# A change to a kernel

A Trainium2 kernel in raw Bass. Each change is traced through the code before it is run; then its result is given, and at the end why.

## The inputs

From the reference program:

~~~python
kernel_name = 'mk_gnn_preln_d4_gnn_r8_64db58'
~~~

The reference program's inputs, by name, type and shape:

~~~text
x: float32 [12500, 128]
src: int32 [200000]
dst: int32 [200000]
edge_weight: float32 [200000]
node_vec1: float32 [12500, 1]
L0_gnn_W1: float32 [128, 256]
L0_gnn_b1: float32 [256]
L0_gnn_W2: float32 [256, 128]
L0_gnn_b2: float32 [128]
L1_gnn_W: float32 [128, 128]
L1_gnn_b: float32 [128]
L2_gnn_W: float32 [128, 128]
L2_gnn_b: float32 [128]
L3_gnn_Wf: float32 [256, 1]
L3_gnn_bf: float32 [1]
L3_gnn_f_gamma: float32 [1]
L3_gnn_f_beta: float32 [1]
L3_gnn_Wg: float32 [4, 256, 32]
L3_gnn_bg: float32 [4, 32]
L3_gnn_g_gamma: float32 [4, 32]
L3_gnn_g_beta: float32 [4, 32]
L3_gnn_n_gamma: float32 [128]
L3_gnn_n_beta: float32 [128]
~~~

## The kernel

This version passes the check below. Parts that the changes do not touch are left out, as marked.

~~~python
from contextlib import ExitStack
import concourse.bass as bass
import concourse.mybir as mybir
P = 128
F = 128
GT = 8
SLOTS = 4 * GT
READY_STEP = 4
RGROUPS = 8
LEAD = 4
Z_RGROUPS = 4
Z_LEAD = 2
# ... lines 13 to 18 stand in the diff
ACW = F + 2
ZW = ACW + 1
Z_BANKS = 6
GRAM_LAG = 3
PSLOTS = 4
# ... lines 24 to 29 left out
class Steps:
    def __init__(self, eng, sem, start, per_round):
        self.eng, self.sem, self.start, self.n, self.per_round = eng, sem, start, 0, per_round
    def __call__(self, ins):
        self.n += 1
        ins.then_inc(self.sem, 1)
        self.eng.wait_ge(self.sem, self.start + self.n)
    def end(self):
        assert self.n == self.per_round, self.n
def gnn_kernel(nc, x, src, dst, edge_weight, node_vec1, L0_W1, L0_b1, L0_W2, L0_b2, L1_W, L1_b, L2_W, L2_b,
               Wf, bf, f_gamma, f_beta, Wg, bg, g_gamma, g_beta, n_gamma, n_beta, out):
    f32, i32, i16, u16 = mybir.dt.float32, mybir.dt.int32, mybir.dt.int16, mybir.dt.uint16
    ALU, ACT, AX = mybir.AluOpType, mybir.ActivationFunctionType, mybir.AxisListType
# ... lines 43 to 47 left out
    NW = -(-N // P)
    NT = -(-E // P)
    ROUNDS = -(-(NT + NW) // BODY)
    NI = ROUNDS * BODY
    HALVES = 2 * ROUNDS
# ... lines 53 to 58 left out
    NTAB = NI + BODY
    CHUNKS = NW // CW
    assert CHUNKS * CW == NW and NI % P == 0 and TILES >= TROWS >= NT
    IG = NI // P
# ... lines 63 to 68 stand in the diff
    PITCH = 1 << 13
    assert RSLOTS * F <= PITCH and WSLOTS * F * PITCH <= 1 << 24
    assert GT & (GT - 1) == 0 and SLOTS & (SLOTS - 1) == 0 and TB == IG and NT > (TB - 1) * P
    NPAD = NW * P
# ... lines 73 to 75 left out
    CC = CW * F
    SCW = F + 1
    ctx = ExitStack()
    with ctx:
        def sb(name, shape, dt=f32):
            return ctx.enter_context(nc.sbuf_tensor(name, shape, dt))
        def sem(name):
            return ctx.enter_context(nc.semaphore(name))
# ... lines 84 to 90 left out
        zrows = dram("zrows", [HALVES, P, HALF * F])
        dl_rows = dram("dl_rows", [NTAB, P])
        xs = sb("xs", [P, NW, F])
        acc = sb("acc", [P, NW + 1, ACW])
        acc_flat = acc[:].rearrange("p w f -> p (w f)")
        rows_buf = sb("rows_buf", [P, SLOTS * (ACW + ZW)])
        ring_flat = rows_buf[:, 0:SLOTS * ACW]
        ring = ring_flat.rearrange("p (u f) -> p u f", f=ACW)
        zbuf_flat = rows_buf[:, SLOTS * ACW:SLOTS * (ACW + ZW)]
        zbuf = zbuf_flat.rearrange("p (h u f) -> p h u f", h=2, f=ZW)
        wide_ring = rows_buf[:, 0:RSLOTS * F].rearrange("p (u f) -> p u f", f=F)
        onehot = sb("onehot", [P, BODY, P])
        work_flat = sb("work", [P, 2 * HALF * P])
        work = work_flat[:, 0:4 * CC].rearrange("p (a c) -> p a c", a=4)
        dl_tab = sb("dl_tab", [P, NTAB])
        ew_tab = sb("ew_tab", [P, NTAB])
        tile_cols = sb("tile_cols", [P, NW + NI])
        weight_tab = tile_cols[:, 0:NI]
        idx_tab = tile_cols[:, NW:NW + NI].bitcast(i32).rearrange("p (b e) -> p b e", e=P)
        ident = sb("ident", [P, P])
        ones = sb("ones", [P, P])
        zero_row = sb("zero_row", [1, 512])
        iota_col = sb("iota_col", [P, P])
# ... lines 114 to 120 left out
        w1 = sb("w1", [P, HID])
        w2 = sb("w2", [P, HM, F])
        w_l1 = sb("w_l1", [P, F])
        w_l2 = sb("w_l2", [P, F])
# ... lines 125 to 136 stand in the diff
        small = sb("small", [P, 14, NW + 1])
        stats = sb("stats", [P, CW, 6])
        mv = sb("mv", [P, 2, CW, 2])
        sc16 = sb("sc16", [P, 8, HALF])
        psum = ctx.enter_context(nc.psum_tensor("psum", [P, 8, 512], f32))
        bank = [psum[:, b, :] for b in range(8)]
        sums_flat, weights_flat = (psum[:, b:b + ACC_BANKS, :].rearrange("p b f -> p (b f)") for b in (0, ACC_BANKS))
        psum_slots = psum[:].rearrange("p b (k f) -> p (b k) f", f=F)
        s_onehot = sem("onehot_built")
        s_prod = sem("product_done")
        s_added = sem("product_added")
        s_tick = sem("tick")
        def dyn(ap, start, n):
            return ap[:, bass.ds(start, n)]
# ... lines 151 to 156 left out
        def over_w(ap, n=CW):
            return ap.unsqueeze(1).to_broadcast([P, n, F])
# ... lines 159 to 180 left out
        def gate(eng, *waits):
            after(eng, *waits)
            eng.sem_inc(s_tick, 1)
# ... lines 184 to 186 left out
        found_in = [sem(f"found{h}") for h in range(2)]
        got_in = [[sem(f"got_{k}{h}") for h in range(2)] for k in ("dst", "weight")]
        s_lastb, s_lastc, s_dve, s_cnt, s_pe, s_wrows = (sem(n) for n in (
            "last_wide", "last_kept", "setup_dve", "rooted", "setup_pe", "weights_copied"))
        s_cmp, s_idx, s_conv, s_low, s_in, s_ptr, s_item = (sem(n) for n in (
            "tiles_before", "tile_numbers", "tile_dst_float", "edges_before", "edges_before_summed", "row_pointers", "item_tiles"))
        s_tabs, s_tabt, s_tabk, s_win, s_act = (sem(n) for n in (
            "item_numbers", "item_numbers_transposed", "item_numbers_kept", "item_numbers_in", "setup_act"))
        s_dlrow, s_tr, s_kept, s_dlkept = (sem(n) for n in ("dl_row", "transposed", "weights_kept", "dl_kept"))
        s_dlout = [sem(f"dl_out{h}") for h in range(2)]
        onehot_flat = onehot[:].rearrange("p u f -> p (u f)")
# ... lines 198 to 205 left out
        shift = work[:, 1, 0:P]
        wrap = work[:, 1, P:2 * P]
        first = work[:, 1, 2 * P:3 * P]
        pads = work[:, 1, 3 * P:5 * P]
        tile_cnt, row_ptr, bound, item_id, item_w, item_w128, wplus1 = (small[:, k, :] for k in range(7))
        tile_idx = small[:, 7, 0:2 * CW].bitcast(i32)
# ... lines 212 to 218 stand in the diff
        tile_f = small[:, 7, 2 * CW:2 * CW + IG]
        tile_slot, tile_group = (small[:, 8, k:k + IG].bitcast(i32) for k in (2 * CW, 2 * CW + IG))
        tile_last = small[:, 9, IG:IG + RG]
        item_wi, item_wg = (small[:, 9, IG + RG + k * IG:IG + RG + (k + 1) * IG].bitcast(i32) for k in range(2))
# ... lines 223 to 228 stand in the diff
        tcol = small[:, 13, 0:2].bitcast(i32)
        no_dst = work[0:BODY, 0, 2 * F:3 * F]
        found = ring_flat[:, 0:2 * CC].rearrange("p (b k f) -> p b k f", b=2, f=F)
        found_i = found.bitcast(i32)
# ... lines 233 to 236 left out
        le = work_flat[:, 2 * CC:2 * CC + IG * NW].rearrange("p (g w) -> p g w", g=IG)
# ... lines 238 to 240 left out
        with nc.Block() as block:
# ... lines 242 to 288 left out
            def _(sp):
                sp.wait_ge(s_pad, 3)
                full = (NT - 1) * P
                sp.dma_start(last_i[:, 0:LASTS], dst[0:LASTS * P].rearrange("(t e) -> t e", e=P)[:, P - 1:P].rearrange("t o -> o t")).then_inc(s_last, 16)
                for rows_of, a, pad, s_copied in ((dst_rows, dst, pads.bitcast(i32)[:, P:2 * P], s_rows),
                                                  (ew_rows, edge_weight, pads[:, 0:P], s_wrows)):
                    sp.dma_start(rows_of[0:NT - 1, :], a[0:full].rearrange("(t e) -> t e", e=P)).then_inc(s_copied, 16)
                    sp.dma_start(rows_of[NT - 1:NT, 0:ETAIL], a[full:E].rearrange("(t e) -> t e", t=1)).then_inc(s_copied, 16)
# ... lines 297 to 303 left out
                if NT - 1 > main:
                    sp.dma_start(src_i[0:NT - 1 - main, TB - 1, :], src[main * P:full].rearrange("(t e) -> t e", e=P)).then_inc(s_src, 16)
                else:
                    sp.sem_inc(s_src, 16)
                sp.dma_start(src_i[NT - 1 - main:NT - main, TB - 1, 0:ETAIL], src[full:E].rearrange("(t e) -> t e", t=1)).then_inc(s_src, 16)
                sp.wait_ge(s_tabk, 1)
                for k, (tab, step) in enumerate(((WIN, 1), (SLOT, 1), (READY.bitcast(i16), READY_STEP))):
                    sp.dma_start(tab[:, 0:NI // step], tabs_t[k * IG:(k + 1) * IG, step - 1::step]).then_inc(s_win, 16)
                sp.dma_start(RELEASE[:, 0:RG * P], tabs_t[3 * IG:TABS, :].bitcast(u16)).then_inc(s_win, 16)
                for k in range(2):
# ... lines 314 to 326 stand in the diff
            def _(act):
                act.wait_ge(s_pad, 3)
                loads = [
                    (w1[:], L0_W1), (w2[:], L0_W2.rearrange("(m p) f -> p m f", p=P)),
# ... lines 331 to 344 left out
                for to, of in loads:
                    act.dma_start(to, of).then_inc(s_weights, 16)
# ... lines 347 to 351 left out
                nc.scalar.copy(src_f, src_i).then_inc(s_srcf, 1)
                for k, b in enumerate(range(0, TB, 4)):
                    act.wait_ge(s_srct, k + 1)
                    n = min(4, TB - b)
                    nc.scalar.copy(src_i[:, b:b + n, :], bank[7][:, 0:n * P].rearrange("p (b e) -> p b e", e=P)).then_inc(s_srck, 1)
# ... lines 357 to 359 left out
                def convert(c, h, c2):
                    gate(act, (found_in[h], 16 * CW * c2 + 16 * CW))
                    nc.scalar.copy(found[:, h], found_i[:, h]).then_inc(s_conv, 1)
                skewed(act, (0, convert))
                act.wait_ge(s_dve, SEARCHED + 3)
                nc.scalar.activation(deg_r, deg, ACT.Sqrt).then_inc(s_cnt, 1)
                act.wait_ge(s_tabt, 1)
# ... lines 367 to 372 stand in the diff
                last.then_inc(s_tabk, 1)
                def keep_weights(g, h, _):
                    gate(act, (s_tr, g + 1))
                    nc.scalar.copy(dyn(ew_tab, g * P, P), bank[0][:, 0:P]).then_inc(s_kept, 1)
# ... lines 377 to 380 left out
            def _(dve):
                nc.vector.memset(dl_tab[:, NI:NTAB], -1.0)
                nc.vector.memset(ew_tab[:, NI:NTAB], 0.0)
                nc.vector.memset(no_dst, -1.0).then_inc(s_added, PSLOTS)
# ... lines 385 to 394 left out
                def count_tiles(c, h, _):
                    for k in range(CW):
                        w = c * CW + k
                        gate(dve, (s_cmp, w - 1))
                        nc.vector.tensor_scalar(junk16[(h * CW + k) % 2], last_b, dyn(node_id, w, 1), 0.0, ALU.is_lt, ALU.add,
                                                accum_out=dyn(tile_cnt, w, 1)).then_inc(s_cmp, 1)
                    gate(dve, (s_cmp, c * CW + CW))
                    nc.vector.tensor_scalar(tile_idx[:, h * CW:(h + 1) * CW], dyn(tile_cnt, c * CW, CW), 0.0, None, ALU.add).then_inc(s_idx, 1)
                def count_edges(c, h, _):
                    dve.wait_ge(s_conv, c + 1)
                    nc.vector.tensor_tensor(lower[:, h], found[:, h],
                                            dyn(node_id, c * CW, CW).unsqueeze(2).to_broadcast([P, CW, F]), ALU.is_lt).then_inc(s_low, 1)
                    dve.wait_ge(s_low, c + 1)
                    nc.vector.tensor_reduce(in_tile[:, h * CW:(h + 1) * CW], lower[:, h], AX.X, ALU.add).then_inc(s_in, 1)
                    dve.wait_ge(s_in, c + 1)
                    nc.vector.scalar_tensor_tensor(dyn(row_ptr, c * CW, CW), dyn(tile_cnt, c * CW, CW), float(P),
                                                   in_tile[:, h * CW:(h + 1) * CW], ALU.mult, ALU.add).then_inc(s_ptr, 1)
# ... lines 412 to 417 left out
                step(nc.vector.tensor_tensor(deg, bank[4][:, 0:NW], row_ptr[:, 0:NW], ALU.subtract))
                nc.vector.tensor_scalar(no_edges[:], deg, 0.0, None, ALU.is_equal)
                step(nc.vector.tensor_scalar(deg, deg, 1.0, None, ALU.add))
                step(nc.vector.tensor_tensor(bound[:, 0:NW], bank[5][:, 0:NW], wplus1[:, 0:NW], ALU.add))
# ... lines 422 to 432 stand in the diff
                step(nc.vector.tensor_scalar(tile_group, item_t, GT.bit_length() - 1, None, ALU.arith_shift_right))
                nc.vector.tensor_scalar(slot_at, tile_slot, float(ACW), None, ALU.mult)
                nc.vector.tensor_scalar(ready_at, tile_group, 1.0, None, ALU.add)
# ... lines 436 to 441 stand in the diff
                                             tile_last.unsqueeze(2).to_broadcast([P, RG, NW - 1]), ALU.is_le))
                step(nc.vector.tensor_reduce(release_at, le_g, AX.X, ALU.add))
                step(nc.vector.scalar_tensor_tensor(release_at, release_at, 2.0, tile_last, ALU.add, ALU.add))
                nc.vector.tensor_scalar(release_at, release_at, float(NI), None, ALU.min).then_inc(s_tabs, 1)
                step.end()
                def keep_dl(g, h, _):
                    gate(dve, (s_tr, g + 1))
                    nc.vector.tensor_scalar(dyn(dl_tab, g * P, P), bank[1][:, 0:P], 0.0, None, ALU.add).then_inc(s_dlkept, 1)
# ... lines 450 to 454 left out
                def stage_tiles(g, h, _):
                    after(dve, (s_tr, g - 1))
                    nc.vector.tensor_scalar(tcol[:, h:h + 1], dyn(item_t, g, 1), 0, None, ALU.add).then_inc(s_item, 1)
# ... lines 458 to 462 left out
            def _(pe):
                pe.wait_ge(s_const, 1)
                pe.wait_ge(s_lastc, 1)
                for c in range(0, TROWS, 512):
                    n = min(512, TROWS - c)
                    nc.tensor.matmul(bank[c // 512][:, 0:n], ones[0:1, :], last_f[:, c:c + n], start=True, stop=True).then_inc(s_lastb, 1)
                pe.wait_ge(s_weights, 16 * 17)
                nc.tensor.transpose(bank[6][:, 0:F], wload[:, 0, :], ident[:])
                nc.tensor.transpose(bank[6][:, F:2 * F], wload[:, 1, :], ident[:]).then_inc(s_pe, 1)
# ... lines 472 to 479 left out
                nc.tensor.matmul(bank[4][:, 0:NW], shift, row_ptr[:, 0:NW], start=True, stop=False)
                nc.tensor.matmul(bank[4][:, 0:NW], wrap, row_ptr[:, 1:NW + 1], start=False, stop=True)
                nc.tensor.matmul(bank[5][:, 0:NW], first, tile_cnt[:, 1:NW + 1], start=True, stop=True).then_inc(s_pe, 1)
# ... lines 483 to 489 stand in the diff
                    pe.wait_ge(s_dlrow, g + 1)
                    pe.wait_ge(got_in[1][h], 16 * g2 + 16)
                    nc.tensor.transpose(bank[1][:, 0:P], dl_row[h], ident[:])
                    nc.tensor.transpose(bank[0][:, 0:P], got[h][:, 1, :], ident[:]).then_inc(s_tr, 1)
# ... lines 494 to 498 left out
        class LayerNorm:
            s_stats, s_mv, s_root, s_inv, s_r, s_rb, s_relu = (sem(f"norm_{k}") for k in (
# ... lines 501 to 530 left out
            def done(self, c):
# ... lines 532 to 588 left out
        def table_values(eng, tab, start, n, largest):
            _, vals = nc.values_load_multi_w_load_instructions(
                tab[:, bass.ds(start, n)], engines=[eng.engine], min_val=0, max_val=largest,
                skip_runtime_bounds_check_because="the tables hold numbers of windows, slots and items")
            return vals
        def item_windows(eng, q):
            return table_values(eng, WIN, q * HALF, HALF, NW * ACW)
        def pair_values(eng, tab, q, largest):
            pairs = table_values(eng, tab.bitcast(i32), q * HALF // 2, HALF // 2, largest << 16 | largest)
            return [nc.s_assert_within(half, 0, largest, skip_runtime_bounds_check_because="each half word holds one offset of a table")
                    for p in pairs for half in (p % (1 << 16), p // (1 << 16))]
# ... lines 600 to 610 left out
        def pass_over_edges(no, weighted, count_weights):
            items0 = no * NI
            with nc.Block() as block:
                @block.gpsimd
                def _(pool):
                    gather_tiles(pool, no, table, wide_ring, RGROUPS, F)
                @block.sync
                def _(sp):
                    relay_rows(sp, no, RGROUPS, LEAD, s_prod, items0)
                @block.vector
                def _(dve):
                    for q in range(HALVES):
                        if q >= 2:
                            dve.wait_ge(s_prod, items0 + (q - 1) * HALF)
                        for u in range(HALF):
                            col = q * HALF + u
                            last = nc.vector.tensor_scalar(
                                onehot[:, q % 2 * HALF + u, :], iota_col[:], dl_tab[:, col:col + 1],
                                ew_tab[:, col:col + 1] if weighted else None, ALU.is_equal, ALU.mult if weighted else ALU.bypass)
                        last.then_inc(s_onehot, 1)
                @block.scalar
                def _(act):
                    def fill(g):
                        sums, held = acc_group(g)
                        last = nc.scalar.copy(held, sums)
                        if count_weights:
                            sums, held = weight_group(g)
# ... lines 638 to 642 left out
                    for g in range(GROUPS):
# ... lines 644 to 646 left out
                        sums, held = acc_group(g)
                        last = nc.scalar.copy(sums, held)
                        if count_weights:
                            sums, held = weight_group(g)
# ... lines 651 to 656 left out
                def _(pe):
# ... lines 658 to 660 left out
                    for q in range(HALVES):
# ... lines 662 to 665 left out
                        for u in range(HALF):
# ... lines 667 to 669 left out
                            col = q * HALF + u
                            m = onehot[:, q % 2 * HALF + u, :]
                            held = dyn(sums_flat, plan[u] // PITCH, F)
# ... lines 673 to 682 left out
            def _(dve):
                nc.vector.tensor_tensor(deg_r, dinv[:], is_node[:], ALU.mult).then_inc(s_mask, 1)
                dve.wait_ge(s_mask, 1)
                def variance(c, h, _):
                    dve.sem_inc(s_tick, 1)
                    ln.variance(dve, c, h)
                skewed(dve, (1, lambda c, h, _: ln.factors(dve, c, h)), (0, variance))
            @block.scalar
            def _(act):
                skewed(act, (1, lambda c, h, _: ln.relu(act, c, h)), (0, lambda c, h, _: ln.root(act, c, h)))
            @block.gpsimd
            def _(pool):
                pool.wait_ge(s_b2, 48)
                with pool.Fori(0, CHUNKS) as c:
                    gate(pool, ln.done(c))
                    nc.gpsimd.tensor_tensor(windows(xs, c * CW, CW), windows(xs, c * CW, CW), over_w(wide[:, 0, 0:F]), ALU.add)
            @block.sync
            def _(sp):
                for k, b in enumerate((L0_b2, L1_b, L2_b)):
                    sp.dma_start(wide[:, k, 0:F], b.partition_broadcast(P)).then_inc(s_b2, 16)
                store_tables(sp, 0, ln.done)
                sp.wait_ge(s_b2, 48)
# ... lines 705 to 710 left out
        with nc.Block() as block:
            @block.gpsimd
            def _(pool):
                def scale(c, h, _):
                    gate(pool, (s_tr, c - 1))
                    nc.gpsimd.tensor_tensor(chunk(y[h]), windows(acc, c * CW, CW), over_f(dyn(dinv, c * CW, CW)), ALU.mult).then_inc(s_y, 1)
                skewed(pool, (0, scale))
# ... lines 718 to 734 left out
                def transpose(c, h, _):
                    after(pe, (s_y, c + 1), (s_kept, c))
                    transpose_chunk(y[h], s_tr)
# ... lines 738 to 770 left out
            def _(sp):
                store_tables(sp, 1, lambda c: (s_rows, c + 1))
# ... lines 773 to 776 left out
        with nc.Block() as block:
            @block.vector
            def _(dve):
                def add_conv(c, h, _):
                    gate(dve, (s_y, c + 1))
                    xc = windows(xs, c * CW, CW)
                    nc.vector.tensor_tensor(xc, xc, chunk(y[h]), ALU.add).then_inc(s_x, 1)
                def variance(c, h, _):
                    gate(dve, (s_x, c + 1))
                    ln.variance(dve, c, h)
                skewed(dve, (1, lambda c, h, _: ln.factors(dve, c, h)), (0, add_conv), (0, variance))
                dve.wait_ge(s_tot, CHUNKS + 1)
                nc.vector.tensor_copy(wide[:, 0, 0:F], bank[0][:, 0:F])
            @block.scalar
            def _(act):
                def relu(c, h, c2):
                    after(act, (s_tot, c - 1), (s_stored_of[h], 16 * c2))
                    ln.relu(act, c, h)
                def clear(c, h, _):
                    gate(act, (s_y, c + 1))
                    nc.scalar.copy(windows(acc, c * CW, CW), chunk(zeros))
                act.wait_ge(s_zero, 1)
                skewed(act, (1, relu), (0, clear), (0, lambda c, h, _: ln.root(act, c, h)))
            @block.gpsimd
            def _(pool):
                nc.gpsimd.memset(zeros, 0.0).then_inc(s_zero, 1)
                def scale(c, h, _):
                    gate(pool, (s_x, c - 1))
                    nc.gpsimd.tensor_tensor(chunk(y[h]), windows(acc, c * CW, CW), over_f(dyn(dinv, c * CW, CW)), ALU.mult).then_inc(s_y, 1)
                def add_bias(c, h, _):
                    gate(pool, ln.done(c))
                    nc.gpsimd.tensor_tensor(windows(xs, c * CW, CW), windows(xs, c * CW, CW), over_w(wide[:, 1, 0:F]), ALU.add)
                skewed(pool, (0, scale), (3, add_bias))
# ... lines 810 to 822 left out
            def _(sp):
                def store(c, h, _):
                    gate(sp, ln.done(c))
                    sp.dma_start(node_rows(table, c), chunk(h_out[h])).then_inc(s_stored_of[h], 16)
                skewed(sp, (0, store))
                for h in range(2):
                    sp.wait_ge(s_stored_of[h], 16 * (CHUNKS // 2))
# ... lines 830 to 838 left out
            def _(pool):
                def difference(c, h, _):
                    gate(pool, (s_sq, c - 1), (s_tr, c - 1))
                    nc.gpsimd.tensor_tensor(chunk(y[h]), over_w(wide[:, 0, 0:F]), windows(acc, c * CW, CW), ALU.subtract).then_inc(s_y, 1)
                def add_bias(c, h, _):
                    gate(pool, ln.done(c))
                    nc.gpsimd.tensor_tensor(windows(xs, c * CW, CW), windows(xs, c * CW, CW), over_w(wide[:, 2, 0:F]), ALU.add)
                skewed(pool, (0, difference), (4, add_bias))
# ... lines 847 to 871 left out
            def _(pe):
                def transpose(c, h, _):
                    after(pe, (s_y, c + 1), (s_kept, c))
                    transpose_chunk(y[h], s_tr)
                def linear(c, h, _):
                    after(pe, (s_kept, c + 1), (s_x, c))
                    linear_chunk(y_t[h], w_l1[:], s_lin)
                skewed(pe, (0, transpose), (1, linear))
# ... lines 880 to 893 left out
            def _(sp):
                store_tables(sp, 2, ln.done)
# ... lines 896 to 910 left out
        with nc.Block() as block:
            @block.gpsimd
            def _(pool):
                def scale(c, h, _):
                    gate(pool, (s_tr, c - 1))
                    nc.gpsimd.tensor_tensor(chunk(y[h]), windows(acc, c * CW, CW), over_f(dyn(dinv2, c * CW, CW)), ALU.mult).then_inc(s_y, 1)
                def add_h(c, h, _):
                    gate(pool, ln.done(c))
                    nc.gpsimd.tensor_tensor(windows(xs, c * CW, CW), windows(xs, c * CW, CW), chunk(h_out[h]), ALU.add).then_inc(s_added_h, 1)
                skewed(pool, (0, scale), (3, add_h))
# ... lines 921 to 941 left out
            def _(pe):
                def transpose(c, h, _):
                    after(pe, (s_y, c + 1), (s_kept, c), (s_hkept, c - 3))
                    transpose_chunk(y[h], s_tr)
# ... lines 946 to 948 left out
                def transpose_h(c, h, _):
                    ahead = min(c + 4, CHUNKS) if isinstance(c, int) else c + 4
# ... lines 951 to 981 left out
            def _(sp):
                def store(c, h, _):
                    gate(sp, (s_kept1, c + 1), (s_kept2, c + 1))
                    sp.dma_start(node_rows(ptable, c), pstage[h]).then_inc(s_stored_of[h], 16)
                skewed(sp, (0, store))
                for h in range(2):
                    sp.wait_ge(s_stored_of[h], 16 * CHUNKS)
# ... lines 989 to 993 left out
        items0 = no * NI
# ... lines 995 to 1002 left out
        with nc.Block() as block:
            @block.gpsimd
            def _(pool):
                gather_tiles(pool, no, ptable, ring, Z_RGROUPS, ACW)
            @block.sync
            def _(sp):
                relay_rows(sp, no, Z_RGROUPS, Z_LEAD, s_added, PSLOTS)
# ... lines 1010 to 1043 left out
            def _(pe):
                nc.tensor.matmul(gram, zero_row[:, 0:P], zero_row[:, 0:ZW], start=True, stop=False, skip_group_check=True).then_inc(s_gram0, 1)
                pe.wait_ge(s_ones, 1)
                def multiply(n):
                    h, u = n // HALF % 2, n % HALF
                    pe.wait_ge(s_added, PSLOTS + n + 1)
                    nc.tensor.matmul(gram, zbuf[:, h, u, 0:F], zbuf[:, h, u, :], start=False, stop=n == NI - 1,
                                     skip_group_check=True).then_inc(s_gram, 1)
                for q in range(HALVES):
                    at = pair_values(pe, WIN, q, (NW - 1) * ACW)
# ... lines 1054 to 1066 left out
            def _(act):
# ... lines 1068 to 1085 left out
                act.wait_ge(s_dl, 16 * HALVES)
        s_v, s_root, s_wide, s_silu, s_exp, s_sums = (sem(n) for n in ("bn_steps", "bn_root", "bn_wide", "bn_silu", "bn_exp", "bn_sums"))
# ... lines 1088 to 1092 left out
        with nc.Block() as block:
            @block.vector
            def _(dve):
# ... lines 1096 to 1108 left out
                step(nc.vector.reciprocal(var, var))
                step(nc.vector.tensor_tensor(scale_r, var, rows[:, GAMMA, :], ALU.mult))
                step(nc.vector.tensor_tensor(mean, mean, rows[:, BGF, :], ALU.add))
                step(nc.vector.tensor_tensor(shift_r, rows[:, BGF, :], mean, ALU.subtract))
# ... lines 1113 to 1129 stand in the diff
                nc.scalar.activation(var, var, ACT.Sqrt, bias=eps_ln[0:1, :]).then_inc(s_root, 1)
                act.wait_ge(s_v, 16)
                nc.scalar.activation(score_tab, score_tab, ACT.Silu).then_inc(s_silu, 1)
                act.wait_ge(s_silu, 1)
                nc.scalar.activation(score_tab, score_tab, ACT.Exp).then_inc(s_exp, 1)
            @block.tensor
            def _(pe):
                pe.wait_ge(s_v, 3)
                nc.tensor.matmul(z_stats[0:1, 0:F], z_col, ident[:], start=True, stop=True, skip_group_check=True)
                nc.tensor.matmul(z_stats[0:1, F:SCW], ones[:, 0:1], s_col, start=True, stop=True, skip_group_check=True)
# ... lines 1140 to 1235 stand in the diff
        no_sums = buffers[2][:, 0:F]
        squares = buffers[0:2]
        den, inv = small[:, 0, 0:NW], small[:, 1, 0:NW]
        mean, factor, gamma, beta = (wide[:, k, 0:F] for k in range(4))
        BY_DVE = 4
        with nc.Block() as block:
            @block.vector
            def _(dve):
# ... lines 1244 to 1248 left out
                with dve.Fori(0, CHUNKS) as c:
                    hc = windows(acc, c * CW, CW)
                    nc.vector.tensor_tensor(hc, hc, over_f(dyn(inv, c * CW, CW)), ALU.mult).then_inc(s_h, 1)
# ... lines 1252 to 1254 left out
                with dve.Fori(0, CHUNKS - 1) as c:
                    hc = windows(acc, c * CW, CW)
                    nc.vector.tensor_tensor(hc, hc, over_w(mean), ALU.subtract).then_inc(s_cen, 1)
# ... lines 1258 to 1260 left out
                nc.vector.tensor_scalar(acc[:, NW - 1, 0:F], acc[:, NW - 1, 0:F], is_node[:, NW - 1:NW], None, ALU.mult).then_inc(s_cen, 1)
# ... lines 1262 to 1270 left out
                def scale(c, h, _):
                    dve.sem_inc(s_tick, 1)
                    hc = windows(acc, c * CW, CW)
                    nc.vector.tensor_tensor(hc, hc, over_w(factor), ALU.mult).then_inc(s_scaled, 1)
                def add(c, h, _):
# ... lines 1276 to 1292 left out
            def _(act):
                def square(c, h, _):
                    gate(act, (s_cen, c + 1), (s_tot, CHUNKS + c))
                    nc.scalar.activation(chunk(squares[h]), windows(acc, c * CW, CW), ACT.Square).then_inc(s_sq, 1)
                skewed(act, (0, square))
                act.wait_ge(s_v, 5)
                nc.scalar.activation(factor, factor, ACT.Sqrt, bias=eps_ln[:]).then_inc(s_root, 1)
# ... lines 1300 to 1343 left out
~~~

## The check

Each version is built for the chip and then run in the instruction-level simulator with its race detector on. The run must end, and the outputs must be finite and agree with the reference within bounds. A version can fail by a data race, a semaphore race, a deadlock, NaN or inf, wrong values, a read of memory that it has not written, or a refusal by the build. The simulator fills memory that was never written with NaN and refuses most reads of bytes that still belong to an earlier tile.

## Change 1, to the kernel above

~~~diff
--- before.py
+++ after.py
@@ -13,6 +13,9 @@
 BLOCK = 8
 GROUP = 4
 ACC_BANKS = 4
+M_GROUP = 3
+M_BANKS = 7
+M_LAG = 6
 HALF = 16
 BODY = 2 * HALF
 CW = 7
@@ -63,6 +66,8 @@
     TB = -(-TILES // P)
     RG = -(-TGROUPS // P)
     GROUPS = -(-NW // GROUP)
+    M_GROUPS = NW // M_GROUP + 1
+    assert (NW - 1) // M_GROUP == NW // M_GROUP and (NW + 1) % M_GROUP == 0
     WSLOTS = ACC_BANKS * GROUP
     WAITS = 2 * (HALF // BLOCK)
     SPLIT = -(-IG // 2)
@@ -125,12 +130,14 @@
         w_z = sb("w_z", [P, 2, SCW])
         b1c = sb("b1c", [P, HM])
         score_tab = ew_tab[:, 0:NI]
-        rows_all = sb("rows", [9, max(7 * SCW, NI // 2, SPLIT * P)])
+        rows_all = sb("rows", [10, max(7 * SCW, NI // 2, SPLIT * P)])
         rows = rows_all[0:1, 0:7 * SCW].rearrange("o (a f) -> o a f", f=SCW)
         WIN, SLOT = (rows_all[k:k + 1, :].bitcast(i16) for k in range(1, 3))
-        READY, RELEASE, BOUND = (rows_all[k:k + 1, :].bitcast(u16) for k in range(3, 6))
+        READY, RELEASE = (rows_all[k:k + 1, :].bitcast(u16) for k in range(3, 5))
+        SUM_AT = rows_all[5:6, :].bitcast(i16)
         PLAN = [rows_all[6 + k:7 + k, 0:SPLIT * P].bitcast(i32) for k in range(2)]
         GATES = rows_all[8:9, 0:HALVES * WAITS // 2].bitcast(u16)
+        FULL_AT = rows_all[9:10, :].bitcast(i16)
         BGF, GAMMA, BETA, RT0, RT1, RT2, RT3 = range(7)
         wide = sb("wide", [P, 4, SCW])
         eps_ln = sb("eps_ln", [P, 1])
@@ -212,7 +219,8 @@
         in_tile = small[:, 8, 0:2 * CW]
         item_t = small[:, 9, 0:IG].bitcast(i32)
         TABS = 3 * IG + RG
-        field_at, need_at = (small[:, 10, TABS + k * IG:TABS + (k + 1) * IG] for k in range(2))
+        field_at, need_at, sum_at, full_at = (small[:, 10, TABS + k * IG:TABS + (k + 1) * IG] for k in range(4))
+        full_sevens = small[:, 9, IG + RG + 4 * IG:IG + RG + 5 * IG]
         bound_tab = sb("bound_tab", [1, GROUPS], u16)
         win_at, slot_at, ready_at = (small[:, 10, k * IG:(k + 1) * IG] for k in range(3))
         release_at = small[:, 10, 3 * IG:TABS]
@@ -223,6 +231,8 @@
         tile_rslot, item_slot = (small[:, 9, IG + RG + k * IG:IG + RG + (k + 1) * IG].bitcast(i32) for k in (2, 3))
         tabs_t = zbuf_flat[0:TABS, 2 * TROWS:2 * TROWS + P // 2].bitcast(i16)
         plan_t = onehot_flat[0:IG, 0:P].bitcast(i32)
+        sum_t = onehot_flat[0:IG, 2 * P:3 * P].bitcast(i16)
+        full_t = onehot_flat[0:IG, 3 * P:4 * P].bitcast(i16)
         gates_t = onehot_flat[0:IG, P:P + P // HALF * WAITS // 2].bitcast(u16).rearrange("g (a k) -> g a k", k=WAITS)
         deg = small[:, 11, 0:NW]
         deg_r = small[:, 12, 0:NW]
@@ -314,13 +324,15 @@
                     g0, g1 = k * SPLIT, min(IG, (k + 1) * SPLIT)
                     sp.dma_start(PLAN[k][:, 0:(g1 - g0) * P], plan_t[g0:g1, :]).then_inc(s_win, 16)
                 sp.dma_start(GATES, gates_t.rearrange("g a k -> g (a k)")).then_inc(s_win, 16)
+                sp.dma_start(SUM_AT[:, 0:NI], sum_t[:, 0:P]).then_inc(s_win, 16)
+                sp.dma_start(FULL_AT[:, 0:NI], full_t[:, 0:P]).then_inc(s_win, 16)
                 sp.wait_ge(s_added, PSLOTS)
                 sp.dma_start(dl_rows[NI:NTAB, :], no_dst).then_inc(s_win, 16)
                 def store_dl(g, h, _):
                     gate(sp, (s_dlrow, g + 1))
                     sp.dma_start(dl_rows[bass.ds(g * P, P), :], dl_row[h]).then_inc(s_dlout[h], 16)
                 skewed(sp, (0, store_dl), n=IG)
-                sp.wait_ge(s_win, 8 * 16)
+                sp.wait_ge(s_win, 10 * 16)
                 for h in range(2):
                     sp.wait_ge(s_dlout[h], 16 * ((IG + 1 - h) // 2))
             @block.scalar
@@ -367,6 +379,8 @@
                 nc.scalar.copy(tabs_t, bank[2][0:TABS, 0:P])
                 items_t, ready_t, need_t = (bank[2][0:IG, k * P:(k + 1) * P] for k in range(1, 4))
                 nc.scalar.copy(plan_t, items_t)
+                for k, to in enumerate((sum_t, full_t)):
+                    nc.scalar.copy(to[:, 0:P], bank[3][0:IG, k * P:(k + 1) * P])
                 for k, of in enumerate((ready_t, need_t)):
                     last_of = of.rearrange("g (a b i) -> g a b i", b=HALF // BLOCK, i=BLOCK)[:, :, :, BLOCK - 1]
                     last = nc.scalar.copy(gates_t[:, :, k::2], last_of)
@@ -422,11 +436,15 @@
                 step(nc.vector.tensor_tensor(le, bound[:, 0:NW].unsqueeze(1).to_broadcast([P, IG, NW]),
                                              item_id[:, 0:IG].unsqueeze(2).to_broadcast([P, IG, NW]), ALU.is_le))
                 step(nc.vector.tensor_reduce(item_w[:, 0:IG], le, AX.X, ALU.add))
+                nc.vector.tensor_reduce(full_at, le[:, :, M_GROUP - 1::M_GROUP], AX.X, ALU.add)
+                nc.vector.tensor_reduce(full_sevens, le[:, :, M_GROUP * M_BANKS - 1::M_GROUP * M_BANKS], AX.X, ALU.add)
                 nc.vector.tensor_scalar(item_w128[:, 0:IG], item_w[:, 0:IG], float(P), None, ALU.mult)
                 step(nc.vector.tensor_tensor(tile_f, item_id[:, 0:IG], item_w[:, 0:IG], ALU.subtract))
                 nc.vector.tensor_scalar(win_at, item_w[:, 0:IG], float(ACW), None, ALU.mult)
                 nc.vector.tensor_copy(item_wi, item_w[:, 0:IG])
+                nc.vector.tensor_scalar(sum_at, item_w[:, 0:IG], float(SCW), None, ALU.mult)
                 step(nc.vector.tensor_copy(item_t, tile_f))
+                nc.vector.scalar_tensor_tensor(sum_at, full_at, float(512 - M_GROUP * SCW), sum_at, ALU.mult, ALU.add)
                 nc.vector.tensor_scalar(tile_slot, item_t, SLOTS - 1, None, ALU.bitwise_and)
                 nc.vector.tensor_scalar(tile_rslot, item_t, RSLOTS - 1, F.bit_length() - 1, ALU.bitwise_and, ALU.logical_shift_left)
                 nc.vector.tensor_scalar(item_slot, item_wi, WSLOTS - 1, None, ALU.bitwise_and)
@@ -436,6 +454,7 @@
                 nc.vector.scalar_tensor_tensor(field_at, item_slot, float(F * PITCH), tile_rslot, ALU.mult, ALU.add)
                 step(nc.vector.tensor_scalar(item_wg, item_wi, GROUP.bit_length() - 1, None, ALU.arith_shift_right))
                 nc.vector.tensor_scalar(need_at, item_wg, 1.0, None, ALU.add)
+                nc.vector.scalar_tensor_tensor(sum_at, full_sevens, -float(512 * M_BANKS), sum_at, ALU.mult, ALU.add)
                 nc.vector.tensor_scalar(bound_tab[:, 0:GROUPS - 1], bound[0:1, GROUP - 1:GROUP * (GROUPS - 1):GROUP], float(NI), None, ALU.min)
                 nc.vector.memset(bound_tab[:, GROUPS - 1:GROUPS], NI)
                 step(nc.vector.tensor_tensor(le_g, bank[5][:, 0:NW - 1].unsqueeze(1).to_broadcast([P, RG, NW - 1]),
@@ -483,7 +502,9 @@
                 pe.wait_ge(s_tabs, 1)
                 nc.tensor.transpose(bank[2][0:TABS, 0:P], small[:, 10, 0:TABS], ident[:])
                 for k, of in enumerate((field_at, ready_at, need_at)):
-                    last = nc.tensor.transpose(bank[2][0:IG, (k + 1) * P:(k + 2) * P], of, ident[:])
+                    nc.tensor.transpose(bank[2][0:IG, (k + 1) * P:(k + 2) * P], of, ident[:])
+                for k, of in enumerate((sum_at, full_at)):
+                    last = nc.tensor.transpose(bank[3][0:IG, k * P:(k + 1) * P], of, ident[:])
                 last.then_inc(s_tabt, 1)
                 def transpose_group(g, h, g2):
                     after(pe, (s_kept, g), (s_dlkept, g))
@@ -1113,17 +1134,14 @@
                 step(nc.vector.tensor_tensor(shift_r, shift_r, scale_r, ALU.mult))
                 step(nc.vector.tensor_tensor(shift_r, shift_r, rows[:, BETA, :], ALU.add))
                 dve.wait_ge(s_wide, 1)
-                step(nc.vector.tensor_copy(wide[:, 0:2, :], bank[6][:, 0:2 * SCW].rearrange("p (a f) -> p a f", a=2)))
+                step(nc.vector.tensor_copy(wide[:, 0:2, :], bank[7][:, 0:2 * SCW].rearrange("p (a f) -> p a f", a=2)))
                 step(nc.vector.tensor_scalar(score_tab, score_tab, wide[:, 0, F:SCW], wide[:, 1, F:SCW], ALU.mult, ALU.add))
-                nc.vector.memset(acc[:, 0:NW // 2, 0:SCW], 0.0)
+                nc.vector.memset(wide[:, 2, :], 0.0)
                 for b in (ring, zbuf[:].rearrange("p h u f -> p (h u) f")):
                     nc.vector.memset(b[:, :, F:SCW], 1.0)
                 dve.wait_ge(s_exp, 1)
                 step(nc.vector.scalar_tensor_tensor(weight_tab[:], score_tab, HUGE, weight_tab[:], ALU.min, ALU.mult))
                 step.end()
-            @block.gpsimd
-            def _(pool):
-                nc.gpsimd.memset(acc[:, NW // 2:NW + 1, 0:SCW], 0.0)
             @block.scalar
             def _(act):
                 act.wait_ge(s_v, 8)
@@ -1140,96 +1158,111 @@
                 nc.tensor.matmul(z_stats[0:1, SCW:SCW + F], ones[:, 0:1], diagonal, start=True, stop=True, skip_group_check=True)
                 nc.tensor.matmul(z_stats[0:1, SCW + F:2 * SCW], ones[:, 0:1], sq_col, start=True, stop=True, skip_group_check=True).then_inc(s_sums, 1)
                 pe.wait_ge(s_v, 14)
-                nc.tensor.matmul(bank[6][:, 0:2 * SCW], ones[0:1, :], rows[:, RT2:RT3 + 1, :].rearrange("p a f -> p (a f)"),
+                nc.tensor.matmul(bank[7][:, 0:2 * SCW], ones[0:1, :], rows[:, RT2:RT3 + 1, :].rearrange("p a f -> p (a f)"),
                                  start=True, stop=True).then_inc(s_wide, 1)
         s_z = [sem(f"msg_z{h}") for h in range(2)]
-        s_scaled, s_bn, s_bn2, s_msg = (sem(n) for n in ("msg_scaled", "msg_bn", "msg_bn_rest", "msg_ready"))
+        s_scaled, s_bn, s_msg, s_pool_onehot, s_read, s_slot = (sem(n) for n in (
+            "msg_scaled", "msg_bn", "msg_ready", "msg_pool_onehot", "msg_group_read", "msg_group_cleared"))
         no = 5
         items0 = no * NI
-        added0 = NI
         z_in = work_flat[:].rearrange("p (h u f) -> p h u f", h=2, f=F)
-        msg = [b[:, h * HALF:(h + 1) * HALF, :] for b in (ring[:], zbuf[:].rearrange("p h u f -> p (h u) f")) for h in range(2)]
-        MROUNDS = HALVES // 4
-        assert MROUNDS * 4 == HALVES
-        BY_POOL = 14
-        SHIFT_AT = 10
+        msg = [b[:, h * HALF:(h + 1) * HALF, :] for b in (ring, zbuf[:].rearrange("p h u f -> p (h u) f")) for h in range(2)]
+        MSGS = len(msg)
+        BY_VECTOR = 8
+        GW = M_GROUP * SCW
+        z_scale, z_shift = bank[7][:, 0:F], bank[7][:, SCW:SCW + F]
+        no_sums = wide[:, 2, :].unsqueeze(1).to_broadcast([P, M_GROUP, SCW])
+        group_sums = psum[:, 0:M_BANKS, 0:GW]
+        sums_at = psum[:, 0:M_BANKS, :].rearrange("p b f -> p (b f)")
+        M_SLOTS = (NI - 1) // M_GROUP
         oh0 = (no - 1) * HALVES
+        def build(eng, q, u):
+            col = q * HALF + u
+            return eng.tensor_scalar(onehot[:, q % 2 * HALF + u, :], iota_col[:], dl_tab[:, col:col + 1],
+                                     weight_tab[:, col:col + 1], ALU.is_equal, ALU.mult)
         with nc.Block() as block:
             @block.sync
             def _(sp):
-                def load_z(h, q):
-                    sp.dma_start(z_in[:, h], zrows[bass.ds(q, 1), :, :].rearrange("o p (u f) -> p (o u) f", f=F)).then_inc(s_z[h], 16)
-                load_z(0, 0)
-                load_z(1, 1)
-                with sp.Fori(0, ROUNDS - 1) as i:
-                    for h in range(2):
-                        gate(sp, (s_scaled, 2 * i + h + 1))
-                        load_z(h, 2 * i + h + 2)
+                for q in range(HALVES):
+                    if q >= 2:
+                        sp.wait_ge(s_scaled, q - 1)
+                    sp.dma_start(z_in[:, q % 2], zrows[q].rearrange("p (u f) -> p u f", f=F)).then_inc(s_z[q % 2], 16)
             @block.gpsimd
             def _(pool):
-                with pool.Fori(0, MROUNDS) as i:
-                    for b in range(4):
-                        q = 4 * i + b
-                        gate(pool, (s_added, PSLOTS + added0 - 4 * HALF + (q + 1) * HALF))
-                        pool.wait_ge(s_z[b % 2], 32 * i + 16 * (b // 2) + 16)
-                        nc.gpsimd.tensor_tensor(msg[b][:, :, 0:F], z_in[:, b % 2], over_w(wide[:, 0, 0:F], HALF), ALU.mult).then_inc(s_scaled, 1)
-                        pool.wait_ge(s_scaled, q + 1)
-                        some = msg[b][:, 0:BY_POOL, 0:F]
-                        nc.gpsimd.tensor_tensor(some, some, over_w(wide[:, 1, 0:F], BY_POOL), ALU.add).then_inc(s_bn, 1)
+                for q in range(HALVES):
+                    if q >= 2:
+                        pool.wait_ge(s_prod, items0 + (q - 1) * HALF)
+                    for u in range(BY_VECTOR, HALF):
+                        last = build(nc.gpsimd, q, u)
+                    last.then_inc(s_pool_onehot, 1)
+            @block.vector
+            def _(dve):
+                def scale(q):
+                    if q >= MSGS:
+                        dve.wait_ge(s_prod, items0 + (q - MSGS + 1) * HALF)
+                    dve.wait_ge(s_z[q % 2], 16 * (q // 2 + 1))
+                    nc.vector.tensor_tensor(msg[q % MSGS][:, :, 0:F], z_in[:, q % 2], over_w(z_scale, HALF), ALU.mult).then_inc(s_scaled, 1)
+                def shift(q):
+                    dve.wait_ge(s_scaled, q + 1)
+                    m = msg[q % MSGS][:, :, 0:F]
+                    nc.vector.tensor_tensor(m, m, over_w(z_shift, HALF), ALU.add).then_inc(s_bn, 1)
+                for q in range(2):
+                    scale(q)
+                    shift(q)
+                for q in range(HALVES):
+                    if q >= 2:
+                        dve.wait_ge(s_prod, items0 + (q - 1) * HALF)
+                    for u in range(BY_VECTOR // 2):
+                        build(nc.vector, q, u)
+                    if q + 1 < HALVES and q >= 1:
+                        scale(q + 1)
+                    for u in range(BY_VECTOR // 2, BY_VECTOR):
+                        last = build(nc.vector, q, u)
+                    last.then_inc(s_onehot, 1)
+                    if q + 1 < HALVES and q >= 1:
+                        shift(q + 1)
             @block.scalar
             def _(act):
-                with act.Fori(0, MROUNDS) as i:
-                    for b in range(4):
-                        q = 4 * i + b
-                        gate(act, (s_bn, q + 1), (s_bn2, q + 1))
-                        nc.scalar.activation(msg[b][:, :, 0:F], msg[b][:, :, 0:F], ACT.Silu).then_inc(s_msg, 1)
-            @block.vector
-            def _(dve):
-                def matrix(h, q, u):
-                    col = q * HALF + u
-                    ins = nc.vector.tensor_scalar(onehot[:, h * HALF + u, :], iota_col[:], dyn(dl_tab, col, 1),
-                                                  dyn(weight_tab, col, 1), ALU.is_equal, ALU.mult)
-                    if u in (HALF // 2 - 1, HALF - 1):
-                        ins.then_inc(s_onehot, 1)
-                def shift_rest(b, q):
-                    dve.wait_ge(s_scaled, q + 1)
-                    rest = msg[b][:, BY_POOL:HALF, 0:F]
-                    nc.vector.tensor_tensor(rest, rest, over_w(wide[:, 1, 0:F], HALF - BY_POOL), ALU.add).then_inc(s_bn2, 1)
-                def step(i, b, ahead):
-                    q = 4 * i + b
-                    h = b % 2
-                    at = item_windows(dve, q)
-                    for u in range(HALF):
-                        if ahead == 2 and u == SHIFT_AT:
-                            shift_rest((b + 2) % 4, q + 2)
-                        if ahead >= 1:
-                            matrix(1 - h, q + 1, u)
-                        n = q * HALF + u
-                        dve.wait_ge(s_prod, items0 + n + 1)
-                        dve.wait_ge(s_added, PSLOTS + added0 + n)
-                        a = acc_flat[:, bass.ds(at[u], SCW)]
-                        nc.vector.tensor_tensor(a, a, bank[u % PSLOTS][:, 0:SCW], ALU.add).then_inc(s_added, 1)
-                for u in range(HALF):
-                    matrix(0, 0, u)
-                for q in range(2):
-                    shift_rest(q, q)
-                with dve.Fori(0, MROUNDS - 1) as i:
-                    for b in range(4):
-                        step(i, b, 2)
-                for b in range(4):
-                    step(MROUNDS - 1, b, min(2, 3 - b))
+                def silu(q):
+                    act.wait_ge(s_bn, q + 1)
+                    m = msg[q % MSGS][:, :, 0:F]
+                    nc.scalar.activation(m, m, ACT.Silu).then_inc(s_msg, 1)
+                silu(0)
+                silu(1)
+                done = 2
+                full = [0]
+                for c in range(M_SLOTS):
+                    if c % 6 == 0:
+                        full = full[-1:] + list(table_values(act, FULL_AT[:, M_GROUP::M_GROUP], c, min(6, M_SLOTS - c), M_GROUPS - 1))
+                    before, after_c = full[c % 6], full[c % 6 + 1]
+                    act.wait_ge(s_prod, items0 + M_GROUP * (c + 1))
+                    held = group_sums[:, bass.ds((after_c + M_BANKS - 1) % M_BANKS, 1), :].rearrange("p o (k f) -> p (o k) f", f=SCW)
+                    sums = acc[:, bass.ds(before * M_GROUP, M_GROUP), 0:SCW]
+                    nc.scalar.copy(sums, held).then_inc(s_read, 1)
+                    act.wait_ge(s_read, c + 1)
+                    nc.scalar.copy(held, no_sums).then_inc(s_slot, 1)
+                    if done < HALVES and M_GROUP * (c + 1) >= (done - 2) * HALF + HALF // 2:
+                        silu(done)
+                        done += 1
+                act.wait_ge(s_prod, items0 + NI)
+                last = (M_GROUPS - 1) % M_BANKS
+                nc.scalar.copy(acc[:, NW + 1 - M_GROUP:NW + 1, 0:SCW], group_sums[:, last, :].rearrange("p (k f) -> p k f", f=SCW))
             @block.tensor
             def _(pe):
-                with pe.Fori(0, MROUNDS) as i:
-                    for b in range(4):
-                        q = 4 * i + b
-                        pe.wait_ge(s_msg, q + 1)
-                        for u in range(HALF):
-                            if u in (0, HALF // 2):
-                                pe.wait_ge(s_onehot, oh0 + 2 * q + 1 + u // (HALF // 2))
-                            pe.wait_ge(s_added, added0 + q * HALF + u + 1)
-                            nc.tensor.matmul(bank[u % PSLOTS][:, 0:SCW], onehot[:, b % 2 * HALF + u, :], msg[b][:, u, 0:SCW],
-                                             start=True, stop=True).then_inc(s_prod, 1)
+                for b in range(M_BANKS):
+                    nc.tensor.matmul(bank[b], zero_row[:, 0:P], zero_row[:], start=True, stop=True, skip_group_check=True)
+                for q in range(HALVES):
+                    at = pair_values(pe, SUM_AT, q, (M_BANKS - 1) * 512 + (M_GROUP - 1) * SCW)
+                    pe.wait_ge(s_msg, q + 1)
+                    pe.wait_ge(s_onehot, oh0 + q + 1)
+                    for u in range(HALF):
+                        n = q * HALF + u
+                        if u == BY_VECTOR:
+                            pe.wait_ge(s_pool_onehot, q + 1)
+                        if n % M_GROUP == 0 and n // M_GROUP >= M_LAG:
+                            pe.wait_ge(s_slot, n // M_GROUP - M_LAG + 1)
+                        nc.tensor.matmul(dyn(sums_at, at[u], SCW), onehot[:, q % 2 * HALF + u, :], msg[q % MSGS][:, u, 0:SCW],
+                                         start=False, stop=False, skip_group_check=True).then_inc(s_prod, 1)
         s_v, s_h, s_tot, s_cen, s_sq, s_root, s_wide, s_zero, s_beta, s_scaled, s_y, s_y2, s_out = (sem(n) for n in (
             "end_steps", "end_h", "end_total", "end_centred", "end_square", "end_root", "end_wide", "end_zero", "end_beta",
             "end_scaled", "end_y", "end_y_rest", "end_out"))
~~~

### Trace

1. Hunks in order.
   - Constants M_GROUP=3, M_BANKS=7, M_LAG=6; M_GROUPS and two asserts.
   - `rows_all` grows to 10 rows; row 5 becomes SUM_AT, row 9 FULL_AT.
   - `small` row 10 gains `sum_at`, `full_at`; row 9 gains `full_sevens`.
   - `sum_t`, `full_t` are views of `onehot_flat`.
   - SP adds two DMAs on `s_win`, and the final wait becomes 160.
   - ACT copies bank 3 into `sum_t`, `full_t`.
   - DVE computes the new tables; PE transposes them into bank 3.
   - The normalisation broadcast moves from bank 6 to bank 7; the `acc` memsets go and `wide[:, 2, :]` is zeroed.
   - The message pass is rewritten: accumulation in banks 0 to 6, ACT copying groups to `acc` and clearing banks, DVE and Pool building one-hots.

2. Offsets. SCW=129. For window w, group g=w//3: `w*129 + g*(512-387) - 3584*(g//7)` = `(w%3)*129 + (g%7)*512`. For w=22: g=7, 2838+875-3584=129, bank 0, column 129, as wanted. `le[:, :, 2::3]` counts closed windows 2, 5, ..., which is floor(item_w/3); `20::21` counts every seventh group. The greatest value is 3072+258=3330, which fits int16 and is the bound passed to `pair_values`.

3. Setup ordering. `full_at` and `full_sevens` precede `step(... tile_f ...)`; `sum_at` is first written before `step(nc.vector.tensor_copy(item_t, tile_f))`. The second update follows that step; the third follows `step(... item_wg ...)`. No call to `step` is added, so the round count holds. `s_tabs` comes after all of them.

4. Transfer. The last transpose into bank 3 carries `s_tabt`. ACT copies `sum_t` and `full_t` before the gate copy that carries `s_tabk`. SP waits for it. Counting `s_win`: three tables, RELEASE, two PLAN, GATES, SUM_AT, FULL_AT, dl_rows = 10, so 160 is right. Other uses of `onehot_flat` stand in lines left out.

5. Broadcast in bank 7. PE writes it after `s_v` 14 and DVE copies it after `s_wide`. In the message pass `z_scale` and `z_shift` are each the one PSUM input of a DVE `tensor_tensor`; the other input is in SBUF. Pool reads only `iota_col`, `dl_tab` and `weight_tab`, all SBUF. Nothing else in the new pass touches bank 7.

6. Does accumulation start correctly? PE writes zeros over all 512 columns of banks 0 to 6 with `start=True`, which sets the written-bits. Later matmuls have `start=False` and add. The Trainium skill's PSUM page states that ScalarE writes leave those bits alone, so after ACT zeroes a bank the next group adds onto zero. This holds.

7. Message buffers. SP load 2 waits `s_scaled` 1. `scale(4)` reuses msg[0] after `s_prod` items0+16. `shift` waits `s_scaled` q+1; `silu` waits `s_bn`; PE waits `s_msg`. One-hot half q%2 is rebuilt by DVE and Pool after `s_prod` items0+(q-1)*16, and PE waits `s_onehot` for columns 0 to 7 and `s_pool_onehot` at u=8. These close.

8. Progress. `silu(2)` issues once 3(c+1) ≥ 8, at c=2, needing `shift(2)`, which DVE runs in q=1 without any product. For a middle half, `silu(done)` issues with (done-2)*16+8 products seen, and `shift(done)` needs only (done-2)*16. PE waits a slot count six groups of items behind. No cycle.

9. Can PE write a bank that ACT is reading? While ACT works on slot c, `s_slot` is at most c, so PE reaches at most item 3c+17. `bound` adds w+1 to a tile count, so a window advances at most one per item. If `after_c = before+1`, ACT holds bank before%7; item 3c+17 is at most group before+6, another bank. If `after_c = before`, ACT holds bank (before-1)%7; item 3c+3 is still at most window 3·before+2, so item 3c+17 is at most group before+5. Banks stay apart.

10. Coverage of `acc`. A completed group is copied when `after_c` rises. Unchanged slots copy a previously cleared bank into the current group's place, to be overwritten later. The tail copies bank (M_GROUPS-1)%7 to windows NW-2..NW, replacing the removed memset of window NW as well. Values would come out right.

11. ACT against itself. Slot c does:
   `nc.scalar.copy(sums, held).then_inc(s_read, 1)`, `act.wait_ge(s_read, c + 1)`, `nc.scalar.copy(held, no_sums).then_inc(s_slot, 1)`.
   Slot c+1 begins with `act.wait_ge(s_prod, items0 + M_GROUP * (c + 2))` and then reads its own `held`. If groups do not advance, `after` is the same in both slots, so both name the same bank. Example: slots 0 and 1 with items 0 to 6 in group 0 give bank 6 both times. Slot 0 writes zeros to bank 6; slot 1 reads bank 6. Is the write's completion awaited?

12. The candidates are these. `s_slot` is waited only by PE. `s_read` c+1 belongs to the read before the write. `s_prod`: product 3c+5 is issued after PE's wait at n=3c+3, which is `s_slot` ≥ c+1-5 = c-4, so it proves clears through slot c-5, never slot c. `table_values` every sixth slot reads FULL_AT and waits for nothing on `s_slot`. A `silu` between them waits `s_bn`, which also reaches back only through earlier products.

13. Does ACT's queue order suffice? The PSUM page calls that queue strict FIFO, which is issue order; back-to-back ACTIVATEs overlap by about 93 ns per the Trainium skill's ScalarE page, so the next read may begin before the former write has ended. The surrounding code waits for precisely such pairs: `act.wait_ge(s_silu, 1)` between Silu and Exp on `score_tab`, and `s_read` here for read-then-write. The write-then-read across slots has no such wait.

14. Reach. Groups number NW//3+1 while slots number about NI/3; with several items per window most consecutive slots keep `after`, so the pair recurs throughout the pass. The stale data would land only in `acc` places overwritten later, so values would likely survive; the unordered access remains.

15. Weighing. The riskiest cross-engine point, PE against ACT on a bank, closes by M_LAG. The open place is the ACT clear followed by an ACT read of the same PSUM bank with no wait, present on every schedule. Residual doubt is whether the detector takes one queue's order as enough. The forecast is a data race.

Verdict before the run: it fails with a data race (chance of passing: 34 in 100).

### Result

The version failed with a data race.

~~~text
RaceCondition: Single-core race (core 0)
READ(psum) without proper synchronization with prior op WRITE(psum) which is Activation instruction #1462, but this READ is only synchronized with Activation instructions through #1461.
Prior Instruction I-203195 : ACT TensorCopy wait:S[msg_group_read]>=1 out=[dt.float32@psum_set:R[Activation_tmp_203192][[4096, 128], [1, 387]]] in=[dt.float32@wide_set+258:[[516, 128], [0, 3], [1, 129]]]  update:S[msg_group_cleared]++1
Current Instruction I-203197 : ACT TensorCopy out=[dt.float32@acc_set:R[Activation_tmp_203214][[12870, 128], [130, 3], [1, 129]]] in=[dt.float32@psum_set:R[Activation_tmp_203206][[4096, 128], [1, 387]]]  update:S[msg_group_read]++1
~~~

## Trying a fix

Steps 11 to 13 found this fault. In the message, I-203195 is the clear into `held` of slot 0, instruction #1462, which waits msg_group_read>=1; I-203197 is the copy of slot 1 that reads `held`, synchronised only through #1461. The repair is to await msg_group_cleared before the next slot's read.

~~~diff
--- before.py
+++ after.py
@@ -1242,4 +1242,5 @@
                     act.wait_ge(s_read, c + 1)
                     nc.scalar.copy(held, no_sums).then_inc(s_slot, 1)
+                    act.wait_ge(s_slot, c + 1)
                     if done < HALVES and M_GROUP * (c + 1) >= (done - 2) * HALF + HALF // 2:
                         silu(done)
~~~

Each clear is now complete before the next slot reads or clears a bank, and before the tail copy. The count is exact: slot c adds the increment c+1, and only ACT increments `s_slot`, so the wait needs no other engine and cannot close a cycle. The `acc` writes are already ordered by `s_read`. The risk left is a second fault further on in the rewritten pass or in a left-out line that relied on the old counts. Chance of passing: 82 in 100.

The patched version passed the check.

The run confirms that awaiting each clear removes the reported race and leaves no other in the simulator; the patched version was not run on a chip. It cures the fault. The one line covers both the next slot's read and the tail copy. It also orders a little more than the fault needs: a `silu` or `table_values` call that follows the clear, neither of which touches the cleared bank, now waits for it too.

## Why change 1 failed

The rule comes from the message: a PSUM write and a later read of it on one engine need a wait, direct or through another engine, that follows the write's completion, or an explicit drain, since queue order alone is not counted. Before the change ACT neither read nor wrote PSUM in this pass; DVE added each product to `acc` behind `dve.wait_ge(s_added, PSLOTS + added0 + n)`, which awaited its own previous add.

On a chip the early read is a real hazard: the Trainium skill's VectorE page reports a stale same-engine read for ScalarE too. Yet stale sums would land only in an `acc` group that a later copy overwrites, and for bank 6 here old and new data are both zero. By the code no output changes (not run).

The trace in hindsight. The real cause was reached. Steps 11 and 12 decided it: the repeated bank, then the search for a wait, which found none. Recounted: PE's wait at n=3c+3 is `s_slot` >= c-4, clears through slot c-5; PE reaches item 3c+17 during slot c; the offset for w=22 is 2838+875-3584=129; the largest is 3330; `s_win` takes ten DMAs. All agree with the code. Step 1's two asserts are one added assert line with two conditions, on which nothing rests.

The result settles step 15's doubt: the detector does not accept queue order between two ACT instructions. Step 4 left other uses of `onehot_flat` to unprinted lines, and the forecast did not rest on them; the patched version passed with those uses untouched. Step 14's view that values survive fits the code, but no run compared the outputs without the wait.

To carry over. When a loop is rewritten so that an engine clears a PSUM bank and may read the same bank on its next trip, look for a wait on that engine that covers the clear. It may be a wait for the clear's own increment, or for an increment that another engine makes after it has waited for that clear. Another engine's wait orders the pair only through such a chain, and here the chain through PE reaches back only to slot c-5.
